# Semaphore counters rebased to start from one in the tower, norm, attention and FFN phases, with an initial raise before each phase

A Trainium2 kernel in raw Bass, reviewed for correctness before it was run.

## The reference

~~~python
import numpy as np
import jax
import jax.numpy as jnp
def _softmax(x, axis=-1):
    return jax.nn.softmax(x, axis=axis)
def _gelu(x):
    return jax.nn.gelu(x, approximate=True)
def _silu(x):
    return jax.nn.silu(x)
def _sigmoid(x):
    return jax.nn.sigmoid(x)
def _layernorm(x, axis=-1, eps=1e-05):
    m = jnp.mean(x, axis=axis, keepdims=True)
    v = jnp.var(x, axis=axis, keepdims=True)
    return (x - m) / jnp.sqrt(v + eps)
def _scatter_add(tgt, idx, src, axis=0):
    return tgt.at[idx].add(src)
def _segment_sum(src, seg, n):
    return jax.ops.segment_sum(src, seg, n)
kernel_name = 'mk_vit_tower_cls_d1_tok_img512_r4_ab0b83'
def setup_inputs(seed: int=0):
    np.random.seed(seed)
    _w = jnp.asarray
    def _rec_inputs():
        import jax
        import jax.numpy as jnp
        _rk = jax.random.key(seed)
        x = 7.57192e-06 + 1.00007 * jax.random.normal(jax.random.fold_in(_rk, 1), (64, 3, 224, 224), jnp.float32)
        cls_tok = 0.02 * jax.random.normal(jax.random.fold_in(_rk, 5), (1, 1, 128), jnp.float32)
        return (x, cls_tok)
    x, cls_tok = _rec_inputs()
    def _L0_tok_setup():
        import jax, jax.numpy as jnp
        import numpy as np
        DEPTH = 4
        HEADS = 8
        DIM = 128
        HID = 256
        P = 16
        IMG = 224
        GRID = IMG // P
        NPATCH = GRID * GRID
        NTOK = NPATCH + 1
        BATCH = 64
        EPS = 1e-05
        def layernorm(x, w, b):
            mu = jnp.mean(x, axis=-1, keepdims=True)
            var = jnp.mean(jnp.square(x - mu), axis=-1, keepdims=True)
            return (x - mu) * jax.lax.rsqrt(var + EPS) * w + b
        key = jax.random.key(seed)
        ks = jax.random.split(key, 12)
        s = 0.02
        inp = {'x': jax.random.normal(ks[0], (BATCH, 3, IMG, IMG), jnp.float32), 'conv_w': jax.random.normal(ks[1], (3 * P * P, DIM), jnp.float32) * s, 'conv_b': jnp.zeros((DIM,), jnp.float32), 'cls_token': jax.random.normal(ks[2], (1, 1, DIM), jnp.float32) * s, 'pos_embed': jax.random.normal(ks[3], (1, NTOK, DIM), jnp.float32) * s, 'ln1_w': jnp.ones((DEPTH, DIM), jnp.float32), 'ln1_b': jnp.zeros((DEPTH, DIM), jnp.float32), 'qkv_w': jax.random.normal(ks[4], (DEPTH, DIM, 3 * DIM), jnp.float32) * s, 'qkv_b': jnp.zeros((DEPTH, 3 * DIM), jnp.float32), 'proj_w': jax.random.normal(ks[5], (DEPTH, DIM, DIM), jnp.float32) * s, 'proj_b': jnp.zeros((DEPTH, DIM), jnp.float32), 'ln2_w': jnp.ones((DEPTH, DIM), jnp.float32), 'ln2_b': jnp.zeros((DEPTH, DIM), jnp.float32), 'fc1_w': jax.random.normal(ks[6], (DEPTH, DIM, HID), jnp.float32) * s, 'fc1_b': jnp.zeros((DEPTH, HID), jnp.float32), 'fc2_w': jax.random.normal(ks[7], (DEPTH, HID, DIM), jnp.float32) * s, 'fc2_b': jnp.zeros((DEPTH, DIM), jnp.float32), 'norm_w': jnp.ones((DIM,), jnp.float32), 'norm_b': jnp.zeros((DIM,), jnp.float32)}
        return inp
    _L0_tok_all = _L0_tok_setup()
    _L0_tok_in = {k: v for k, v in _L0_tok_all.items() if k in ('conv_w', 'conv_b', 'cls_token', 'pos_embed', 'ln1_w', 'ln1_b', 'qkv_w', 'qkv_b', 'proj_w', 'proj_b', 'ln2_w', 'ln2_b', 'fc1_w', 'fc1_b', 'fc2_w', 'fc2_b', 'norm_w', 'norm_b')}
    del _L0_tok_all
    def _L0_attn_setup():
        import jax, jax.numpy as jnp
        import numpy as np
        NUM_HEADS = 8
        TOPK_RATIO = 0.1
        key = jax.random.key(seed)
        ks = jax.random.split(key, 8)
        B, N, D = (1, 128, 128)
        f = lambda k, s, sc=1.0: jax.random.normal(k, s, dtype=jnp.float32) * sc
        return {'x': f(ks[0], (B, N, D)), 'Wq': f(ks[1], (D, D), 0.02), 'Wk': f(ks[2], (D, D), 0.02), 'Wv': f(ks[3], (D, D), 0.02), 'Wo': f(ks[4], (D, D), 0.02), 'pW1': f(ks[5], (64, 1), 0.5), 'pb1': jnp.zeros((64,), jnp.float32), 'pW2': f(ks[6], (1, 64), 0.5), 'pb2': jnp.zeros((1,), jnp.float32)}
    _L0_attn_all = _L0_attn_setup()
    _L0_attn_in = {k: v for k, v in _L0_attn_all.items() if k in ('Wq', 'Wk', 'Wv', 'Wo', 'pW1', 'pb1', 'pW2', 'pb2')}
    del _L0_attn_all
    def _L0_ffn_setup():
        import jax, jax.numpy as jnp
        import numpy as np
        from jax import lax
        N_HEADS = 8
        D_KEYS = 128
        HALF = D_KEYS // 2
        N_KEYS = 64
        TOP_K = 8
        D_MODEL = 128
        def _forward(queries, Wq, bq, keys, w_down, w_up):
            N, T, D = queries.shape
            x = queries.reshape(-1, D)
            q = (x @ Wq + bq).reshape(-1, N_HEADS, D_KEYS)
            q1, q2 = (q[..., :HALF], q[..., HALF:])
            s1 = jnp.einsum('bhc,hnc->bhn', q1, keys[:, 0])
            s2 = jnp.einsum('bhc,hnc->bhn', q2, keys[:, 1])
            s1t, i1 = lax.top_k(s1, TOP_K)
            s2t, i2 = lax.top_k(s2, TOP_K)
            all_scores = (s1t[..., :, None] + s2t[..., None, :]).reshape(-1, N_HEADS, TOP_K * TOP_K)
            all_idx = (i1[..., :, None] * N_KEYS + i2[..., None, :]).reshape(-1, N_HEADS, TOP_K * TOP_K)
            scores, best = lax.top_k(all_scores, TOP_K)
            indices = jnp.take_along_axis(all_idx, best, axis=-1)
            w_d = w_down[indices]
            w_u = w_up[indices]
            inner = jnp.einsum('bd,bhkd->bhk', x, w_d)
            vals = jax.nn.relu(inner) * jax.nn.softmax(scores, axis=-1)
            out = jnp.einsum('bhk,bhkd->bd', vals, w_u)
            return out.reshape(N, T, D)
        key = jax.random.key(seed)
        ks = jax.random.split(key, 6)
        N, T = (2, 256)
        queries = jax.random.normal(ks[0], (N, T, D_MODEL), dtype=jnp.float32)
        Wq = jax.random.normal(ks[1], (D_MODEL, N_HEADS * D_KEYS), dtype=jnp.float32) / np.sqrt(D_MODEL)
        bq = jnp.zeros((N_HEADS * D_KEYS,), dtype=jnp.float32)
        bound = 1.0 / np.sqrt(HALF)
        keys = jax.random.uniform(ks[2], (N_HEADS, 2, N_KEYS, HALF), dtype=jnp.float32, minval=-bound, maxval=bound)
        w_down = jax.random.normal(ks[3], (N_KEYS * N_KEYS, D_MODEL), dtype=jnp.float32) * 0.02
        w_up = jax.random.normal(ks[4], (N_KEYS * N_KEYS, D_MODEL), dtype=jnp.float32) * 0.02
        return {'queries': queries, 'Wq': Wq, 'bq': bq, 'keys': keys, 'w_down': w_down, 'w_up': w_up}
    _L0_ffn_all = _L0_ffn_setup()
    _L0_ffn_in = {k: v for k, v in _L0_ffn_all.items() if k in ('Wq', 'bq', 'keys', 'w_down', 'w_up')}
    del _L0_ffn_all
    return {'x': x, 'cls_tok': cls_tok, 'L0_tok_conv_w': _L0_tok_in['conv_w'], 'L0_tok_conv_b': _L0_tok_in['conv_b'], 'L0_tok_cls_token': _L0_tok_in['cls_token'], 'L0_tok_pos_embed': _L0_tok_in['pos_embed'], 'L0_tok_ln1_w': _L0_tok_in['ln1_w'], 'L0_tok_ln1_b': _L0_tok_in['ln1_b'], 'L0_tok_qkv_w': _L0_tok_in['qkv_w'], 'L0_tok_qkv_b': _L0_tok_in['qkv_b'], 'L0_tok_proj_w': _L0_tok_in['proj_w'], 'L0_tok_proj_b': _L0_tok_in['proj_b'], 'L0_tok_ln2_w': _L0_tok_in['ln2_w'], 'L0_tok_ln2_b': _L0_tok_in['ln2_b'], 'L0_tok_fc1_w': _L0_tok_in['fc1_w'], 'L0_tok_fc1_b': _L0_tok_in['fc1_b'], 'L0_tok_fc2_w': _L0_tok_in['fc2_w'], 'L0_tok_fc2_b': _L0_tok_in['fc2_b'], 'L0_tok_norm_w': _L0_tok_in['norm_w'], 'L0_tok_norm_b': _L0_tok_in['norm_b'], 'L0_attn_Wq': _L0_attn_in['Wq'], 'L0_attn_Wk': _L0_attn_in['Wk'], 'L0_attn_Wv': _L0_attn_in['Wv'], 'L0_attn_Wo': _L0_attn_in['Wo'], 'L0_attn_pW1': _L0_attn_in['pW1'], 'L0_attn_pb1': _L0_attn_in['pb1'], 'L0_attn_pW2': _L0_attn_in['pW2'], 'L0_attn_pb2': _L0_attn_in['pb2'], 'L0_ffn_Wq': _L0_ffn_in['Wq'], 'L0_ffn_bq': _L0_ffn_in['bq'], 'L0_ffn_keys': _L0_ffn_in['keys'], 'L0_ffn_w_down': _L0_ffn_in['w_down'], 'L0_ffn_w_up': _L0_ffn_in['w_up']}
def reference(x, cls_tok, L0_tok_conv_w, L0_tok_conv_b, L0_tok_cls_token, L0_tok_pos_embed, L0_tok_ln1_w, L0_tok_ln1_b, L0_tok_qkv_w, L0_tok_qkv_b, L0_tok_proj_w, L0_tok_proj_b, L0_tok_ln2_w, L0_tok_ln2_b, L0_tok_fc1_w, L0_tok_fc1_b, L0_tok_fc2_w, L0_tok_fc2_b, L0_tok_norm_w, L0_tok_norm_b, L0_attn_Wq, L0_attn_Wk, L0_attn_Wv, L0_attn_Wo, L0_attn_pW1, L0_attn_pb1, L0_attn_pW2, L0_attn_pb2, L0_ffn_Wq, L0_ffn_bq, L0_ffn_keys, L0_ffn_w_down, L0_ffn_w_up):
    import jax
    import jax.numpy as jnp
    def _L0_tok_ref(x, conv_w, conv_b, cls_token, pos_embed, ln1_w, ln1_b, qkv_w, qkv_b, proj_w, proj_b, ln2_w, ln2_b, fc1_w, fc1_b, fc2_w, fc2_b, norm_w, norm_b):
        import jax, jax.numpy as jnp
        import numpy as np
        DEPTH = 4
        HEADS = 8
        DIM = 128
        HID = 256
        P = 16
        IMG = 224
        GRID = IMG // P
        NPATCH = GRID * GRID
        NTOK = NPATCH + 1
        BATCH = 64
        EPS = 1e-05
        def layernorm(x, w, b):
            mu = jnp.mean(x, axis=-1, keepdims=True)
            var = jnp.mean(jnp.square(x - mu), axis=-1, keepdims=True)
            return (x - mu) * jax.lax.rsqrt(var + EPS) * w + b
        B = x.shape[0]
        hd = DIM // HEADS
        scale = hd ** (-0.5)
        patches = x.reshape(B, 3, GRID, P, GRID, P)
        patches = patches.transpose(0, 2, 4, 1, 3, 5).reshape(B, NPATCH, 3 * P * P)
        tok = patches @ conv_w + conv_b
        cls = jnp.broadcast_to(cls_token, (B, 1, DIM))
        h = jnp.concatenate([cls, tok], axis=1) + pos_embed
        for i in range(DEPTH):
            y = layernorm(h, ln1_w[i], ln1_b[i])
            qkv = (y @ qkv_w[i] + qkv_b[i]).reshape(B, NTOK, 3, HEADS, hd)
            qkv = qkv.transpose(2, 0, 3, 1, 4)
            q, k, v = (qkv[0], qkv[1], qkv[2])
            attn = jax.nn.softmax(jnp.einsum('bhnd,bhmd->bhnm', q, k) * scale, axis=-1)
            o = jnp.einsum('bhnm,bhmd->bhnd', attn, v)
            o = o.transpose(0, 2, 1, 3).reshape(B, NTOK, DIM)
            h = h + (o @ proj_w[i] + proj_b[i])
            y = layernorm(h, ln2_w[i], ln2_b[i])
            y = jax.nn.gelu(y @ fc1_w[i] + fc1_b[i], approximate=False)
            h = h + (y @ fc2_w[i] + fc2_b[i])
        return layernorm(h, norm_w, norm_b)
    def _L0_attn_ref(x, Wq, Wk, Wv, Wo, pW1, pb1, pW2, pb2):
        import jax, jax.numpy as jnp
        import numpy as np
        NUM_HEADS = 8
        TOPK_RATIO = 0.1
        B, N, D = x.shape
        H = NUM_HEADS
        dh = D // H
        def heads(y):
            return y.reshape(B, N, H, dh).transpose(0, 2, 1, 3)
        Q = heads(x @ Wq.T)
        K = heads(x @ Wk.T)
        V = heads(x @ Wv.T)
        alpha = jnp.einsum('bhnd,bhsd->bhns', Q, K) * dh ** 0.25
        mag = jnp.abs(alpha)
        hid = jax.nn.silu(jax.lax.stop_gradient(mag)[..., None] * pW1[:, 0] + pb1)
        phase = hid @ pW2[0] + pb2[0]
        re = alpha * jnp.cos(phase)
        im = alpha * jnp.sin(phase)
        babs = jnp.sqrt(re * re + im * im)
        probs = babs / (babs.sum(-1, keepdims=True) + 1e-08)
        k = max(1, int(TOPK_RATIO * N))
        tp, ti = jax.lax.top_k(probs, k)
        tp = tp / (tp.sum(-1, keepdims=True) + 1e-08)
        Vg = jax.vmap(jax.vmap(lambda v, i: v[i]))(V, ti)
        out = jnp.einsum('bhnk,bhnkd->bhnd', tp, Vg)
        out = out.transpose(0, 2, 1, 3).reshape(B, N, D)
        return out @ Wo.T
    def _L0_ffn_ref(queries, Wq, bq, keys, w_down, w_up):
        import jax, jax.numpy as jnp
        import numpy as np
        from jax import lax
        N_HEADS = 8
        D_KEYS = 128
        HALF = D_KEYS // 2
        N_KEYS = 64
        TOP_K = 8
        D_MODEL = 128
        def _forward(queries, Wq, bq, keys, w_down, w_up):
            N, T, D = queries.shape
            x = queries.reshape(-1, D)
            q = (x @ Wq + bq).reshape(-1, N_HEADS, D_KEYS)
            q1, q2 = (q[..., :HALF], q[..., HALF:])
            s1 = jnp.einsum('bhc,hnc->bhn', q1, keys[:, 0])
            s2 = jnp.einsum('bhc,hnc->bhn', q2, keys[:, 1])
            s1t, i1 = lax.top_k(s1, TOP_K)
            s2t, i2 = lax.top_k(s2, TOP_K)
            all_scores = (s1t[..., :, None] + s2t[..., None, :]).reshape(-1, N_HEADS, TOP_K * TOP_K)
            all_idx = (i1[..., :, None] * N_KEYS + i2[..., None, :]).reshape(-1, N_HEADS, TOP_K * TOP_K)
            scores, best = lax.top_k(all_scores, TOP_K)
            indices = jnp.take_along_axis(all_idx, best, axis=-1)
            w_d = w_down[indices]
            w_u = w_up[indices]
            inner = jnp.einsum('bd,bhkd->bhk', x, w_d)
            vals = jax.nn.relu(inner) * jax.nn.softmax(scores, axis=-1)
            out = jnp.einsum('bhk,bhkd->bd', vals, w_u)
            return out.reshape(N, T, D)
        return _forward(queries, Wq, bq, keys, w_down, w_up)
    h = _L0_tok_ref(x, L0_tok_conv_w, L0_tok_conv_b, L0_tok_cls_token, L0_tok_pos_embed, L0_tok_ln1_w, L0_tok_ln1_b, L0_tok_qkv_w, L0_tok_qkv_b, L0_tok_proj_w, L0_tok_proj_b, L0_tok_ln2_w, L0_tok_ln2_b, L0_tok_fc1_w, L0_tok_fc1_b, L0_tok_fc2_w, L0_tok_fc2_b, L0_tok_norm_w, L0_tok_norm_b)
    h = jnp.concatenate([jnp.broadcast_to(cls_tok, (h.shape[0], 1, h.shape[2])), h], axis=1)
    h = h + _L0_attn_ref(_layernorm(h, axis=-1), L0_attn_Wq, L0_attn_Wk, L0_attn_Wv, L0_attn_Wo, L0_attn_pW1, L0_attn_pb1, L0_attn_pW2, L0_attn_pb2)
    h = h + _L0_ffn_ref(_layernorm(h, axis=-1), L0_ffn_Wq, L0_ffn_bq, L0_ffn_keys, L0_ffn_w_down, L0_ffn_w_up)
    return h
_drawn_inputs = setup_inputs
def setup_inputs(seed=0):
    import zlib
    import numpy as np
    out = dict(_drawn_inputs(seed))
    spreads = {'L0_tok_conv_b': (0.0, 0.1),
     'L0_tok_ln1_w': (1.0, 0.6),
     'L0_tok_ln1_b': (0.0, 0.489),
     'L0_tok_qkv_b': (0.0, 0.1),
     'L0_tok_proj_b': (0.0, 0.1),
     'L0_tok_ln2_w': (1.0, 0.6),
     'L0_tok_ln2_b': (0.0, 0.667),
     'L0_tok_fc1_b': (0.0, 0.1),
     'L0_tok_fc2_b': (0.0, 0.1),
     'L0_tok_norm_w': (1.0, 0.2),
     'L0_tok_norm_b': (0.0, 0.1),
     'L0_attn_pb1': (0.0, 0.8),
     'L0_ffn_bq': (0.0, 0.8)}
    factors = {'cls_tok': 8.0,
     'L0_tok_cls_token': 8.0,
     'L0_attn_Wq': 5.531,
     'L0_attn_Wk': 5.282,
     'L0_attn_pW1': 8.0,
     'L0_attn_pW2': 8.0,
     'L0_ffn_Wq': 8.0,
     'L0_ffn_keys': 8.0,
     'L0_ffn_w_down': 8.0,
     'L0_ffn_w_up': 8.0}
    for name, (base, spread) in spreads.items():
        noise = np.random.default_rng([zlib.crc32(name.encode()), seed]).standard_normal(out[name].shape)
        drawn = base * np.exp(spread * noise) if base else spread * noise
        out[name] = jnp.asarray(drawn.astype(out[name].dtype))
    for name, factor in factors.items():
        out[name] = (out[name] * factor).astype(out[name].dtype)
    return out
~~~

## The kernel before

This version passed the check below.

Parts that the change does not touch are left out, as marked.

~~~python
from contextlib import ExitStack
import concourse.bass as bass
from concourse import mybir
ALU = mybir.AluOpType
ACT = mybir.ActivationFunctionType
AX = mybir.AxisListType
F32 = mybir.dt.float32
DIM = 128
HEADS = 8
HD = DIM // HEADS
HID = 256
PATCHES = 196
TOK = PATCHES + 1
C = 99
W = 2 * C
KC = 3 * 16 * 16 // 128
G = 4
EPS = 1e-5
QW, KW, VW, PW, F1W, F2W = 0, 256, 512, 640, 768, 1024
VB, PB, F2B = 1280, 1408, 1536
LN1W, LN1B, LN2W, LN2B, QB, KB, F1B = 1664, 1665, 1666, 1667, 1668, 1670, 1672
NW = 1674
class Count:
    def __init__(self, sem, per):
        self.sem, self.per = sem, per
    def after(self, it, k):
        return it * self.per + k
def build_tower(nc, ctx, B, DEPTH, x_in, base_in, convw_in, layer_in, h, ident):
    NG = B // G
    sb = lambda name, shape: ctx.enter_context(nc.sbuf_tensor(name, shape, F32))
    sem = lambda name: ctx.enter_context(nc.semaphore(name))
    XB = 3
    with ExitStack() as c2:
        xbuf = c2.enter_context(nc.sbuf_tensor("xbuf", [128, XB, KC, W], F32))
        convw = c2.enter_context(nc.sbuf_tensor("convw", [128, KC, DIM], F32))
        base = c2.enter_context(nc.sbuf_tensor("base", [C, 2, 2, DIM], F32))
        emb = [c2.enter_context(nc.psum_tensor(f"emb{i}", [C, 2, DIM], F32)) for i in range(2)]
        x_loaded = [sem(f"x_loaded{i}") for i in range(XB)]
        consts_loaded, x_pad, emb_done, emb_taken, base_done = (
            sem(n) for n in ("consts_loaded", "x_pad", "emb_done", "emb_taken", "base_done"))
        block = c2.enter_context(nc.Block())
        @block.sync
        def _(sp):
            sp.wait_ge(x_pad, 1)
            sp.dma_start(convw[:], convw_in).then_inc(consts_loaded, 16)
            sp.dma_start(base[:], base_in).then_inc(consts_loaded, 16)
            for i in range(B):
                if i >= XB:
                    sp.wait_ge(emb_done, i - XB + 1)
                sp.dma_start(xbuf[:, i % XB, :, 0:PATCHES], x_in[i]).then_inc(x_loaded[i % XB], 16)
        @block.tensor
        def _(pe):
            pe.wait_ge(consts_loaded, 32)
            for i in range(B):
                pe.wait_ge(x_loaded[i % XB], 16 * (i // XB + 1))
                if i >= 2:
# ... lines 57 to 71 left out
    with ExitStack() as c2:
        sb = lambda name, shape: c2.enter_context(nc.sbuf_tensor(name, shape, F32))
# ... lines 74 to 89 left out
        SC = [c2.enter_context(nc.psum_tensor(f"SC{i}", [C, 512], F32)) for i in range(2)]
        ST = [c2.enter_context(nc.psum_tensor(f"ST{i}", [C, 2, 512], F32)) for i in range(2)]
        WK = [c2.enter_context(nc.psum_tensor(f"WK{i}", [128, 512], F32)) for i in range(2)]
        uses = []
        for ln in ("ln1", "ln2"):
            for a in range(G // 2):
                uses.append((ln, a))
                if ln == "ln1":
                    uses += [("q0", a), ("q1", a), ("k0", a), ("k1", a), ("v", a)]
                else:
                    uses += [("f1_0", a), ("f1_1", a)]
            if ln == "ln1":
                for j in range(G + 1):
                    if j >= 1:
                        uses.append(("av", j - 1))
                    if j < G:
                        uses.append(("max", j))
                for a in range(G // 2):
                    uses += [("oT", a), ("proj", a)]
        uses += [("f2", a) for a in range(G // 2)]
        assert len(uses) % 2 == 0
        place = {u: (n % 2, n // 2) for n, u in enumerate(uses)}
        work_ready = [Count(sem(f"work_ready{b}"), len(uses) // 2) for b in range(2)]
        work_taken = [Count(sem(f"work_taken{b}"), len(uses) // 2) for b in range(2)]
        wts_loaded = sem("wts_loaded")
        filled = sem("filled")
        spare = sem("spare")
        stats_done = Count(sem("stats_done"), 2 * 2 * G)
        mv_done = Count(sem("mv_done"), 2)
        veps_done = Count(sem("veps_done"), 2)
        rstd_done = Count(sem("rstd_done"), 2)
        z_done = Count(sem("z_done"), 2 * G)
        bias_added = Count(sem("bias_added"), 2)
        scores_ready = Count(sem("scores_ready"), G * HEADS)
        max_done = Count(sem("max_done"), G * HEADS)
        st_ready = Count(sem("st_ready"), G * 4)
        exp_done = Count(sem("exp_done"), G * 4)
        av_done = Count(sem("av_done"), G * 3)
        rsum_done = Count(sem("rsum_done"), G)
        block = c2.enter_context(nc.Block())
        def steps(eng):
            with eng.Fori(0, DEPTH) as layer:
                eng.wait_ge(wts_loaded, layer * 16 + 16)
                eng.sem_inc(spare, 1)
                with eng.Fori(0, NG) as g:
                    yield layer * NG + g, g * G
        def ready(eng, it, use):
            b, n = place[use]
            eng.wait_ge(work_ready[b].sem, work_ready[b].after(it, n + 1))
            return WK[b]
        def taken(eng, it, use):
            b, n = place[use]
            eng.wait_ge(work_taken[b].sem, work_taken[b].after(it, n + 1))
        def free(eng, it, use):
            b, n = place[use]
            eng.wait_ge(work_taken[b].sem, work_taken[b].after(it, n))
            return WK[b]
        def signal_ready(use):
            return work_ready[place[use][0]].sem
        def signal_taken(use):
            return work_taken[place[use][0]].sem
        @block.sync
        def _(sp):
            lastb, lastn = place[("f2", G // 2 - 1)]
            with sp.Fori(0, DEPTH) as layer:
                for b in range(2):
                    sp.wait_ge(work_taken[b].sem, layer * (NG * work_taken[b].per))
                sp.dma_start(wts[:], layer_in[layer]).then_inc(wts_loaded, 16)
        @block.tensor
        def _(pe):
            pe.wait_ge(filled, 4)
            def norm_transposed(it, n, a):
                ps = free(pe, it, (f"ln{n + 1}", a))
                for j in (2 * a, 2 * a + 1):
                    pe.wait_ge(z_done.sem, z_done.after(it, n * G + j + 1))
                    for c in range(2):
                        mm = nc.tensor.transpose(ps[:, (j % 2) * W + c * C:(j % 2) * W + c * C + C], z[:, j, c, :], ident[0:C, 0:C])
                mm.then_inc(signal_ready((f"ln{n + 1}", a)), 1)
            def scores(it, j, hd):
                g, half = hd % 4, hd // 4
                u = j * HEADS + hd
                if u >= 2:
                    pe.wait_ge(max_done.sem, max_done.after(it, u - 1))
                if hd == 0 and j % 2 == 0:
                    for q in ("k0", "k1"):
                        taken(pe, it, (q, j // 2))
                for qc in range(2):
                    mm = nc.tensor.matmul(SC[u % 2][:, qc * W:qc * W + W],
                                          qT[32 * g:32 * g + HD, half, j, qc * C:qc * C + C],
                                          kT[32 * g:32 * g + HD, half, j, :], start=True, stop=True)
                mm.then_inc(scores_ready.sem, 1)
            def scores_t(it, j, p):
                u = j * 4 + p
                if u >= 2:
                    pe.wait_ge(exp_done.sem, exp_done.after(it, u - 1))
                if p == 0:
                    taken(pe, it, ("max", j))
# ... lines 187 to 194 left out
            def attend(it, j, p):
# ... lines 196 to 199 left out
                ps = WK[place[("av", j)][0]]
                pe.wait_ge(exp_done.sem, exp_done.after(it, 4 * j + p + 1))
                for hh in range(2):
                    hd = 2 * p + hh
# ... lines 204 to 214 left out
            for it, img in steps(pe):
# ... lines 216 to 230 left out
                for j in range(G + 1):
# ... lines 232 to 241 left out
                    if j < G:
                        ps = free(pe, it, ("max", j))
                        pe.wait_ge(max_done.sem, max_done.after(it, HEADS * (j + 1)))
                        for half in range(2):
                            for qc in range(2):
# ... lines 247 to 285 left out
        def _(act):
            def flat(t):
                return t.rearrange("p a b -> p (a b)")
            for it, img in steps(act):
                for a in range(G // 2):
# ... lines 291 to 298 left out
                for j in range(G):
                    for p in range(4):
                        u = 4 * j + p
                        act.wait_ge(st_ready.sem, st_ready.after(it, u + 1))
                        if j >= 1:
                            if p < 3:
                                act.wait_ge(av_done.sem, av_done.after(it, 3 * (j - 1) + p + 1))
                            else:
                                ready(act, it, ("av", j - 1))
# ... lines 308 to 321 left out
        def _(dve):
            nc.vector.memset(negmax[:], 0.0).then_inc(filled, 1)
            nc.vector.memset(vaug[:], 1.0).then_inc(filled, 1)
            def normalise(it, img, n):
# ... lines 326 to 328 left out
                for j in range(G):
                    for c in range(2):
                        dve.wait_ge(stats_done.sem, stats_done.after(it, 2 * G * n + 2 * j + c + 1))
                        dve.sem_inc(spare, 1)
                        agg = nc.vector.bn_aggr(mv[:, j, c, :], stats[:, j, c, :])
                agg.then_inc(mv_done.sem, 1)
                dve.wait_ge(rstd_done.sem, rstd_done.after(it, n + 1))
                for j in range(G):
                    for c in range(2):
# ... lines 338 to 340 left out
            def add_to_h(it, img, name, n, a):
                if a == 0:
                    dve.wait_ge(bias_added.sem, bias_added.after(it, n + 1))
                ps = ready(dve, it, (name, a))
                hp = h[:, bass.ds(img + 2 * a, 2), :, :].rearrange("p i c d -> p (i c d)")
                nc.vector.tensor_tensor(hp, hp, ps[0:C, :], ALU.add).then_inc(signal_taken((name, a)), 1)
            for it, img in steps(dve):
                dve.sem_inc(spare, 1)
                normalise(it, img, 0)
                for a in range(G // 2):
# ... lines 351 to 364 left out
                for j in range(G + 1):
                    if j < G:
                        for hd in range(HEADS):
                            u = j * HEADS + hd
                            g, half = hd % 4, hd // 4
                            dve.wait_ge(scores_ready.sem, scores_ready.after(it, u + 1))
                            if hd == 0 and j >= 2:
                                ready(dve, it, ("max", j - 2))
# ... lines 373 to 375 left out
                    if j >= 1:
                        ps = ready(dve, it, ("av", j - 1))
                        pv = ps[0:C, 0:2 * HEADS * (HD + 1)].rearrange("p (n e) -> p n e", e=HD + 1)
                        nc.vector.reciprocal(rsum[:].rearrange("p q h -> p (q h)"), pv[:, :, HD]).then_inc(rsum_done.sem, 1)
                        dve.wait_ge(rsum_done.sem, rsum_done.after(it, j))
                        nc.vector.tensor_tensor(o[:, j - 1].rearrange("p q (h e) -> p (q h) e", e=HD), pv[:, :, 0:HD],
                                                rsum[:].rearrange("p q (h e) -> p (q h) e", e=1).to_broadcast([C, 2 * HEADS, HD]),
# ... lines 383 to 390 left out
                taken(dve, it, ("proj", G // 2 - 1))
                dve.sem_inc(spare, 1)
                normalise(it, img, 1)
                for a in range(G // 2):
                    add_to_h(it, img, "f2", 1, a)
        @block.gpsimd
        def _(pool):
            nc.gpsimd.memset(neghalf[:], -0.5).then_inc(filled, 1)
            nc.gpsimd.memset(rstd[:], 0.0).then_inc(filled, 1)
            pool.wait_ge(filled, 4)
            for it, img in steps(pool):
                for n, col in ((0, PB), (1, F2B)):
                    pool.wait_ge(mv_done.sem, mv_done.after(it, n + 1))
                    pool.sem_inc(spare, 1)
                    nc.gpsimd.tensor_scalar(rstd[:], mv[:, :, :, 1], EPS, None, ALU.add).then_inc(veps_done.sem, 1)
                    pool.wait_ge(veps_done.sem, veps_done.after(it, n + 1))
                    nc.gpsimd.tensor_tensor(rstd[:], rstd[:], neghalf[:], ALU.pow).then_inc(rstd_done.sem, 1)
                    pool.wait_ge(z_done.sem, z_done.after(it, G * n + G))
                    pool.sem_inc(spare, 1)
                    hp = h[:, bass.ds(img, G), :, :].rearrange("p i c d -> p (i c) d")
                    nc.gpsimd.tensor_tensor(hp, hp, wts[0:C, col:col + 128].rearrange("p (n d) -> p n d", n=1)
                                            .to_broadcast([C, 2 * G, DIM]), ALU.add).then_inc(bias_added.sem, 1)
def build_norm(nc, B, normw_in, cls_in, h):
    with ExitStack() as ctx:
        sb = lambda name, shape: ctx.enter_context(nc.sbuf_tensor(name, shape, F32))
        sem = lambda name: ctx.enter_context(nc.semaphore(name))
        wb = sb("norm_wb", [C, 2, DIM])
        stats = sb("n_stats", [C, G, 2, 6])
        mv = sb("n_mv", [C, G, 2, 2])
        rstd = sb("n_rstd", [C, G, 2])
        neghalf = sb("n_neghalf", [C, G, 2])
        z = sb("n_z", [C, 2, G, 2, DIM])
        loaded, spare, filled, cls_stored = sem("norm_loaded"), sem("n_spare"), sem("n_filled"), sem("cls_stored")
        stats_done = Count(sem("n_stats_done"), 2 * G)
        mv_done = Count(sem("n_mv_done"), 1)
        veps_done = Count(sem("n_veps_done"), 1)
        rstd_done = Count(sem("n_rstd_done"), 1)
        z_done = Count(sem("n_z_done"), 1)
        scaled = Count(sem("n_scaled"), 1)
        shifted = Count(sem("n_shifted"), 1)
        block = ctx.enter_context(nc.Block())
        @block.sync
        def _(sp):
            sp.dma_start(wb[:], normw_in).then_inc(loaded, 16)
            sp.wait_ge(shifted.sem, B // G)
            sp.dma_start(h[C - 1:C, :, 1, :], cls_in).then_inc(cls_stored, 16)
            sp.wait_ge(cls_stored, 16)
        @block.vector
        def _(dve):
            dve.wait_ge(loaded, 16)
            with dve.Fori(0, B // G) as it:
                for j in range(G):
                    for c in range(2):
                        nc.vector.bn_stats(stats[:, j, c, :], h[:, it * G + j, c, :]).then_inc(stats_done.sem, 1)
                dve.wait_ge(stats_done.sem, stats_done.after(it, 2 * G))
                dve.sem_inc(spare, 1)
                for j in range(G):
                    for c in range(2):
                        agg = nc.vector.bn_aggr(mv[:, j, c, :], stats[:, j, c, :])
                agg.then_inc(mv_done.sem, 1)
                dve.wait_ge(rstd_done.sem, rstd_done.after(it, 1))
                for j in range(G):
                    for c in range(2):
                        zz = nc.vector.tensor_scalar(z[:, 0, j, c, :], h[:, it * G + j, c, :], mv[:, j, c, 0:1],
                                                     rstd[:, j, c:c + 1], ALU.subtract, ALU.mult)
                zz.then_inc(z_done.sem, 1)
                dve.wait_ge(z_done.sem, z_done.after(it, 1))
                row = lambda n: wb[:, n:n + 1, :].to_broadcast([C, 2 * G, DIM])
                nc.vector.tensor_tensor(z[:, 1].rearrange("p j c d -> p (j c) d"), z[:, 0].rearrange("p j c d -> p (j c) d"),
                                        row(0), ALU.mult).then_inc(scaled.sem, 1)
                dve.wait_ge(scaled.sem, scaled.after(it, 1))
                nc.vector.tensor_tensor(h[:, bass.ds(it * G, G), :, :].rearrange("p j c d -> p (j c) d"),
                                        z[:, 1].rearrange("p j c d -> p (j c) d"), row(1), ALU.add).then_inc(shifted.sem, 1)
        @block.gpsimd
        def _(pool):
            nc.gpsimd.memset(neghalf[:], -0.5).then_inc(filled, 1)
            pool.wait_ge(filled, 1)
            with pool.Fori(0, B // G) as it:
                pool.wait_ge(mv_done.sem, mv_done.after(it, 1))
                pool.sem_inc(spare, 1)
                nc.gpsimd.tensor_scalar(rstd[:], mv[:, :, :, 1], EPS, None, ALU.add).then_inc(veps_done.sem, 1)
                pool.wait_ge(veps_done.sem, veps_done.after(it, 1))
                nc.gpsimd.tensor_tensor(rstd[:], rstd[:], neghalf[:], ALU.pow).then_inc(rstd_done.sem, 1)
AQ, AK, AV, AO = 0, 128, 256, 384
AMASK = 640
ANW = 648
TOPK = W // 10
SEG = 2 * HEADS
def build_attention(nc, B, attw_in, h, ident):
    A = 2
    with ExitStack() as ctx:
        sb = lambda name, shape: ctx.enter_context(nc.sbuf_tensor(name, shape, F32))
        sem = lambda name: ctx.enter_context(nc.semaphore(name))
# ... lines 484 to 500 left out
        oT = sb("a_oT", [128, 2, W])
        SC = [ctx.enter_context(nc.psum_tensor(f"a_SC{i}", [C, 512], F32)) for i in range(2)]
        WT = [ctx.enter_context(nc.psum_tensor(f"a_WT{i}", [C, 512], F32)) for i in range(2)]
        OT = ctx.enter_context(nc.psum_tensor("a_OT", [128, 512], F32))
        PR = ctx.enter_context(nc.psum_tensor("a_PR", [C, 512], F32))
        WK = [ctx.enter_context(nc.psum_tensor(f"a_WK{i}", [128, 512], F32)) for i in range(2)]
        uses = ["z", "q", "k", "v"]
        place = {u: (n % 2, n // 2) for n, u in enumerate(uses)}
        work_ready = [Count(sem(f"a_work_ready{b}"), 2) for b in range(2)]
        work_taken = [Count(sem(f"a_work_taken{b}"), 2) for b in range(2)]
        loaded, spare, filled = sem("a_loaded"), sem("a_spare"), sem("a_filled")
        stats_done = Count(sem("a_stats_done"), 2 * A)
        mv_done = Count(sem("a_mv_done"), 1)
        veps_done = Count(sem("a_veps_done"), 1)
        rstd_done = Count(sem("a_rstd_done"), 1)
        z_done = Count(sem("a_z_done"), 1)
        scores_ready = Count(sem("a_scores_ready"), A * HEADS)
        mag_done = Count(sem("a_mag_done"), A * HEADS)
        found = Count(sem("a_found"), A * 3)
        cleared = Count(sem("a_cleared"), A * 4)
        coef_done = Count(sem("a_coef_done"), A * 7)
        wgt_done = Count(sem("a_wgt_done"), A)
        scaled = Count(sem("a_scaled"), A)
        wT_ready = Count(sem("a_wT_ready"), A * HEADS)
        wT_taken = Count(sem("a_wT_taken"), A * HEADS)
        av_done = Count(sem("a_av_done"), A * HEADS)
        oT_taken = Count(sem("a_oT_taken"), A)
        proj_ready = Count(sem("a_proj_ready"), A)
        added = Count(sem("a_added"), A)
        block = ctx.enter_context(nc.Block())
        steps = lambda eng: eng.Fori(0, B // A)
        def ready(eng, it, use):
            b, n = place[use]
            eng.wait_ge(work_ready[b].sem, work_ready[b].after(it, n + 1))
            return WK[b]
        def taken(eng, it, use):
            b, n = place[use]
            eng.wait_ge(work_taken[b].sem, work_taken[b].after(it, n + 1))
        def free(eng, it, use):
            b, n = place[use]
            eng.wait_ge(work_taken[b].sem, work_taken[b].after(it, n))
            return WK[b]
        def upto(eng, count, it, k):
            eng.wait_ge(count.sem, count.after(it, k))
        @block.sync
        def _(sp):
            sp.dma_start(wts[:], attw_in).then_inc(loaded, 16)
        @block.tensor
        def _(pe):
            pe.wait_ge(loaded, 16)
            with steps(pe) as it:
                ps = free(pe, it, "z")
                upto(pe, z_done, it, 1)
                for j in range(A):
                    for c in range(2):
                        mm = nc.tensor.transpose(ps[:, j * W + c * C:j * W + c * C + C], z[:, j, c, :], ident[0:C, 0:C])
                mm.then_inc(work_ready[place["z"][0]].sem, 1)
                taken(pe, it, "z")
                for name, col in (("q", AQ), ("k", AK)):
# ... lines 560 to 616 left out
        def _(act):
            act.wait_ge(loaded, 16)
            with steps(act) as it:
                ps = ready(act, it, "z")
                nc.scalar.copy(zT[:].rearrange("p a w -> p (a w)"), ps[:, 0:A * W]).then_inc(work_taken[place["z"][0]].sem, 1)
                ps = ready(act, it, "q")
                for hd in range(HEADS):
                    cp = nc.scalar.activation(qm[:, hd].rearrange("p a w -> p (a w)"), ps[:, 0:A * W], ACT.Identity,
                                              scale=wts[:, AMASK + hd:AMASK + hd + 1])
                cp.then_inc(work_taken[place["q"][0]].sem, 1)
                for j in range(A):
                    for hd in range(HEADS):
# ... lines 629 to 647 left out
        def _(dve):
            nc.vector.memset(v[:], 0.0).then_inc(filled, 1)
            dve.wait_ge(filled, 2)
            with steps(dve) as it:
                for j in range(A):
                    for c in range(2):
                        nc.vector.bn_stats(stats[:, j, c, :], h[:, it * A + j, c, :]).then_inc(stats_done.sem, 1)
                upto(dve, stats_done, it, 2 * A)
                dve.sem_inc(spare, 1)
                for j in range(A):
                    for c in range(2):
# ... lines 659 to 666 left out
                ps = ready(dve, it, "k")
                nc.vector.tensor_copy(kT[:].rearrange("p a w -> p (a w)"), ps[:, 0:A * W]).then_inc(work_taken[place["k"][0]].sem, 1)
                ps = ready(dve, it, "v")
                nc.vector.tensor_copy(v[:, :, :, 0:DIM].rearrange("p a c d -> p (a c) d"),
                                      ps[0:C, :].rearrange("p (n d) -> p n d", d=DIM)).then_inc(work_taken[place["v"][0]].sem, 1)
                for j in range(A):
                    upto(dve, mag_done, it, HEADS * (j + 1))
# ... lines 674 to 676 left out
                    lf = left[:, j % 2]
                    dve.sem_inc(spare, 1)
                    for r in range(3):
                        for s in range(SEG):
# ... lines 681 to 683 left out
                        if r == 2:
                            nc.vector.memset(top[:, :, TOPK:24], 0.0).then_inc(cleared.sem, 1)
                            upto(dve, cleared, it, 4 * j + 3)
                        dve.sem_inc(spare, 1)
                        for s in range(SEG):
                            mr = nc.vector.match_replace(lf[:, s, :], top[:, s, 8 * r:8 * r + 8], src[:, s, :], 0.0)
                        mr.then_inc(cleared.sem, 1)
                        upto(dve, cleared, it, 4 * j + r + 1 + (r == 2))
                        dve.sem_inc(spare, 1)
                        src = lf
                    steps_ = [
# ... lines 695 to 710 left out
                for j in range(A):
                    upto(dve, proj_ready, it, j + 1)
                    hp = h[:, bass.ds(it * A + j, 1), :, :].rearrange("p i c d -> p (i c d)")
                    nc.vector.tensor_tensor(hp, hp, PR[:, 0:2 * DIM], ALU.add).then_inc(added.sem, 1)
        @block.gpsimd
        def _(pool):
            nc.gpsimd.memset(neghalf[:], -0.5).then_inc(filled, 1)
            pool.wait_ge(filled, 2)
            with steps(pool) as it:
                upto(pool, mv_done, it, 1)
                pool.sem_inc(spare, 1)
                nc.gpsimd.tensor_scalar(rstd[:], mv[:, :, :, 1], EPS, None, ALU.add).then_inc(veps_done.sem, 1)
                upto(pool, veps_done, it, 1)
                nc.gpsimd.tensor_tensor(rstd[:], rstd[:], neghalf[:], ALU.pow).then_inc(rstd_done.sem, 1)
                for j in range(A):
                    upto(pool, wgt_done, it, j + 1)
                    nc.gpsimd.tensor_tensor(wgt[:], wgt[:], small[:, 5:6, :].rearrange("p o s -> p s o").to_broadcast([C, SEG, W]),
                                            ALU.mult).then_inc(scaled.sem, 1)
FK = 64
TK = 8
NP = 32
TG = 36
GROUPS = ((0, 32), (32, 64), (64, C))
UNIT = 16
def build_ffn(nc, B, ffnq_in, ffnk_in, ffnb_in, iota_in, wdown_in, wup_in, h, ident):
    BF16 = mybir.dt.bfloat16
    U32 = mybir.dt.uint32
    R = SEG * TK
    units = []
    for g, (t0, t1) in enumerate(GROUPS):
        for t in range(t0, t1, UNIT):
            units.append((g, t, min(t + UNIT, t1)))
    per_group = [sum(1 for u in units if u[0] == g) for g in range(len(GROUPS))]
    with ExitStack() as ctx:
        sb = lambda name, shape, dt=F32: ctx.enter_context(nc.sbuf_tensor(name, shape, dt))
        sem = lambda name: ctx.enter_context(nc.semaphore(name))
        bank = lambda name: ctx.enter_context(nc.psum_tensor(name, [128, 512], F32))
# ... lines 748 to 779 left out
        WK = [bank(f"f_WK{i}") for i in range(2)]
        IN = [bank(f"f_IN{i}") for i in range(2)]
        AA = [bank(f"f_AA{i}") for i in range(2)]
        OT = bank("f_OT")
        BK = OT[:, 256:512]
        SLOTS = (AA, IN)
        uses = ["z", "s0", "s1", "s2", "s3", "idx"]
        place = {u: (n % 2, n // 2) for n, u in enumerate(uses)}
        work_ready = [Count(sem(f"f_work_ready{b}"), 3) for b in range(2)]
        work_taken = [Count(sem(f"f_work_taken{b}"), 3) for b in range(2)]
        loaded, big_loaded, spare, filled = sem("f_loaded"), sem("f_big_loaded"), sem("f_spare"), sem("f_filled")
        comp_ready, comp_taken = sem("f_comp_ready"), sem("f_comp_taken")
        dve_step = Count(sem("f_dve_step"), 17)
        stats_done = Count(sem("f_stats_done"), 2)
        mv_done = Count(sem("f_mv_done"), 1)
        veps_done = Count(sem("f_veps_done"), 1)
        rstd_done = Count(sem("f_rstd_done"), 1)
        z_done = Count(sem("f_z_done"), 1)
        diff_done = Count(sem("f_diff_done"), 1)
        exp_done = Count(sem("f_exp_done"), 1)
        cols_done = Count(sem("f_cols_done"), 1)
        inner_ready = Count(sem("f_inner_ready"), 16)
        inner_taken = Count(sem("f_inner_taken"), 16)
        hot_done = Count(sem("f_hot_done"), len(GROUPS))
        hotc_done = Count(sem("f_hotc_done"), len(GROUPS))
        hotp_done = Count(sem("f_hotp_done"), 3 * len(GROUPS))
        aa_ready = [Count(sem(f"f_aa_ready{i}"), len(units[i::2])) for i in range(2)]
        aa_taken = [Count(sem(f"f_aa_taken{i}"), len(units[i::2])) for i in range(2)]
        out_ready = Count(sem("f_out_ready"), 1)
        out_taken = Count(sem("f_out_taken"), 1)
        back_ready = Count(sem("f_back_ready"), 1)
        added = Count(sem("f_added"), 1)
        def upto(eng, count, it, k):
            eng.wait_ge(count.sem, count.after(it, k))
        def ready(eng, it, use):
            b, n = place[use]
            upto(eng, work_ready[b], it, n + 1)
            return WK[b]
        def taken(eng, it, use):
            b, n = place[use]
            upto(eng, work_taken[b], it, n + 1)
        def free(eng, it, use):
            b, n = place[use]
            upto(eng, work_taken[b], it, n)
            return WK[b]
        with ExitStack() as c2:
            qt = c2.enter_context(nc.sbuf_tensor("f_qt", [FK, 2 * HEADS, DIM], F32))
            kt = c2.enter_context(nc.sbuf_tensor("f_kt", [FK, 2 * HEADS, FK], F32))
            bt = c2.enter_context(nc.sbuf_tensor("f_bt", [FK, 2 * HEADS, C], F32))
            numbers = c2.enter_context(nc.sbuf_tensor("f_numbers", [128, 128], F32))
            block = c2.enter_context(nc.Block())
            @block.sync
            def _(sp):
                sp.dma_start(qt[:], ffnq_in).then_inc(loaded, 16)
                sp.dma_start(kt[:], ffnk_in).then_inc(loaded, 16)
                sp.dma_start(bt[:], ffnb_in).then_inc(loaded, 16)
                sp.dma_start(numbers[:], iota_in).then_inc(big_loaded, 16)
                sp.dma_start(wd[:], wdown_in).then_inc(big_loaded, 16)
                sp.dma_start(wu[:], wup_in).then_inc(big_loaded, 16)
            @block.tensor
            def _(pe):
                pe.wait_ge(loaded, 48)
# ... lines 842 to 866 left out
        hotp = sb("f_hotp", [128, 2, 3, NP, TG], BF16)
        block = ctx.enter_context(nc.Block())
        @block.tensor
        def _(pe):
            pe.wait_ge(big_loaded, 48)
            with pe.Fori(0, B) as it:
                ps = free(pe, it, "z")
                upto(pe, z_done, it, 1)
# ... lines 875 to 911 left out
                for i in range(2):
                    upto(pe, aa_taken[i], it, aa_taken[i].per)
                for n in range(NP):
                    mm = nc.tensor.matmul(OT[:, 0:W], wu[:, n, :], act_in[:, n, :], start=(n == 0), stop=(n == NP - 1))
# ... lines 916 to 922 left out
        def _(act):
            with act.Fori(0, B) as it:
                ps = ready(act, it, "z")
                nc.scalar.copy(zT[:], ps[:, 0:W]).then_inc(work_taken[place["z"][0]].sem, 1)
                for n in range(NP // 2):
                    upto(act, inner_ready, it, n + 1)
# ... lines 929 to 937 left out
        def _(dve):
            V = nc.vector
            dve.wait_ge(filled, 2)
            dve.wait_ge(big_loaded, 48)
            with dve.Fori(0, B) as it:
                n_step = [0]
                def then(ins):
                    n_step[0] += 1
                    ins.then_inc(dve_step.sem, 1)
                    upto(dve, dve_step, it, n_step[0])
                    dve.sem_inc(spare, 1)
                for c in range(2):
                    V.bn_stats(stats[:, c, :], h[:, it, c, :]).then_inc(stats_done.sem, 1)
                upto(dve, stats_done, it, 2)
                dve.sem_inc(spare, 1)
                for c in range(2):
                    agg = V.bn_aggr(mv[:, c, :], stats[:, c, :])
# ... lines 955 to 959 left out
                for n in range(4):
                    c, f = n // 2, n % 2
                    ps = ready(dve, it, f"s{n}")
                    V.tensor_tensor(sc[:, c, 4 * f:4 * f + 4].rearrange("p h s k -> p (h s k)"), ps[0:C, :],
                                    bc[:, 512 * f:512 * f + 512], ALU.add).then_inc(work_taken[place[f"s{n}"][0]].sem, 1)
                taken(dve, it, "s2")
                taken(dve, it, "s3")
                dve.sem_inc(spare, 1)
                segs = [(c, hd, side) for c in range(2) for hd in range(HEADS) for side in range(2)]
                for c, hd, side in segs:
# ... lines 970 to 1015 left out
                then(V.tensor_tensor(rest[:, 1, 0:C], rest[:, 0, 0:C], part[:, 1, 0:C], ALU.subtract))
                V.tensor_copy(part[:, 2, 0:C], rest[:, 1, 0:C]).then_inc(work_taken[place["idx"][0]].sem, 1)
                taken(dve, it, "idx")
                def one_hots(g):
# ... lines 1020 to 1052 left out
                upto(dve, added, it, 1)
                dve.sem_inc(spare, 1)
                dve_step.used = n_step[0]
            assert dve_step.used == dve_step.per
        @block.gpsimd
        def _(pool):
            nc.gpsimd.memset(neghalf[:], -0.5).then_inc(filled, 1)
            pool.wait_ge(filled, 3)
            with pool.Fori(0, B) as it:
                upto(pool, mv_done, it, 1)
                pool.sem_inc(spare, 1)
                nc.gpsimd.tensor_scalar(rstd[:], mv[:, :, 1], EPS, None, ALU.add).then_inc(veps_done.sem, 1)
                upto(pool, veps_done, it, 1)
                nc.gpsimd.tensor_tensor(rstd[:], rstd[:], neghalf[:], ALU.pow).then_inc(rstd_done.sem, 1)
def build(nc, B, DEPTH, x_in, base_in, convw_in, layer_in, ident_in, normw_in, cls_in, attw_in, ffnq_in, ffnk_in, ffnb_in, iota_in, wdown_in, wup_in, out, stage=9):
    with ExitStack() as ctx:
        h = ctx.enter_context(nc.sbuf_tensor("h", [C, B, 2, DIM], F32))
        ident = ctx.enter_context(nc.sbuf_tensor("ident", [128, 128], F32))
        ident_loaded = ctx.enter_context(nc.semaphore("ident_loaded"))
        with nc.Block() as block:
            @block.sync
            def _(sp):
                sp.dma_start(ident[:], ident_in).then_inc(ident_loaded, 16)
                sp.wait_ge(ident_loaded, 16)
        with ExitStack() as c2:
            build_tower(nc, c2, B, DEPTH, x_in, base_in, convw_in, layer_in, h, ident)
        if stage >= 2:
# ... lines 1080 to 1083 left out
        with ExitStack() as c2:
            stored = c2.enter_context(nc.semaphore("stored"))
            block = c2.enter_context(nc.Block())
            @block.sync
            def _(sp):
# ... lines 1089 to 1094 left out
def lay_out(inputs, B):
    import numpy as np
    f = np.float32
    x = np.asarray(inputs["x"])[:B]
# ... lines 1099 to 1109 left out
    L = g("qkv_w").shape[0]
# ... lines 1111 to 1140 left out
    SH = 2 * HEADS
# ... lines 1142 to 1146 left out
    wu = q("w_up").reshape(FK, NP, 2, DIM).transpose(2, 0, 1, 3).reshape(128, NP, DIM)
    return {"ffnq_in": fq, "ffnk_in": fk, "ffnb_in": fb, "iota_in": iota, "wdown_in": np.ascontiguousarray(wd),
            "wup_in": np.ascontiguousarray(wu), "normw_in": normw, "cls_in": cls, "attw_in": at, "x_in": x, "base_in": np.ascontiguousarray(base), "convw_in": np.ascontiguousarray(cw),
            "layer_in": wt, "ident_in": np.eye(128, dtype=f)}
def kernel(**inputs):
    import concourse.bacc as bacc
    from concourse.bass_utils import run_bass_kernel_spmd
    B = inputs["x"].shape[0]
    arrays = lay_out(inputs, B)
    nc = bacc.Bacc("TRN2", target_bir_lowering=False, num_devices=1)
    aps = {name: nc.dram_tensor(name, a.shape, mybir.dt.from_np(a.dtype), kind="ExternalInput").ap()
           for name, a in arrays.items()}
    out = nc.dram_tensor("out", (B, W, DIM), F32, kind="ExternalOutput").ap()
    build(nc, B, inputs["L0_tok_qkv_w"].shape[0], out=out, **aps)
    return run_bass_kernel_spmd(nc, [arrays], core_ids=[0]).results[0]["out"]
~~~

## The change

Every counting semaphore of the four phases should begin its life at one instead of zero, so that a wait for "nothing done yet" is a real wait on a value that was raised. `Count.after` adds the offset in a single place, and a class list collects the counters as they are made. `start(nc)` raises each collected counter once from GpSimd, in a block of its own, before the phase's working block opens. The two waits that computed their target by hand now go through `after`.

~~~diff
--- before.py
+++ after.py
@@ -20,12 +20,21 @@
 VB, PB, F2B = 1280, 1408, 1536
 LN1W, LN1B, LN2W, LN2B, QB, KB, F1B = 1664, 1665, 1666, 1667, 1668, 1670, 1672
 NW = 1674
 class Count:
+    made = []
     def __init__(self, sem, per):
         self.sem, self.per = sem, per
+        Count.made.append(self)
     def after(self, it, k):
-        return it * self.per + k
+        return it * self.per + (k + 1)
+def start(nc):
+    with nc.Block() as block:
+        @block.gpsimd
+        def _(pool):
+            for count in Count.made:
+                pool.sem_inc(count.sem, 1)
+    Count.made.clear()
 def build_tower(nc, ctx, B, DEPTH, x_in, base_in, convw_in, layer_in, h, ident):
     NG = B // G
     sb = lambda name, shape: ctx.enter_context(nc.sbuf_tensor(name, shape, F32))
     sem = lambda name: ctx.enter_context(nc.semaphore(name))
@@ -125,8 +134,9 @@
         st_ready = Count(sem("st_ready"), G * 4)
         exp_done = Count(sem("exp_done"), G * 4)
         av_done = Count(sem("av_done"), G * 3)
         rsum_done = Count(sem("rsum_done"), G)
+        start(nc)
         block = c2.enter_context(nc.Block())
         def steps(eng):
             with eng.Fori(0, DEPTH) as layer:
                 eng.wait_ge(wts_loaded, layer * 16 + 16)
@@ -152,9 +162,9 @@
         def _(sp):
             lastb, lastn = place[("f2", G // 2 - 1)]
             with sp.Fori(0, DEPTH) as layer:
                 for b in range(2):
-                    sp.wait_ge(work_taken[b].sem, layer * (NG * work_taken[b].per))
+                    sp.wait_ge(work_taken[b].sem, work_taken[b].after(layer * NG, 0))
                 sp.dma_start(wts[:], layer_in[layer]).then_inc(wts_loaded, 16)
         @block.tensor
         def _(pe):
             pe.wait_ge(filled, 4)
@@ -427,13 +437,14 @@
         rstd_done = Count(sem("n_rstd_done"), 1)
         z_done = Count(sem("n_z_done"), 1)
         scaled = Count(sem("n_scaled"), 1)
         shifted = Count(sem("n_shifted"), 1)
+        start(nc)
         block = ctx.enter_context(nc.Block())
         @block.sync
         def _(sp):
             sp.dma_start(wb[:], normw_in).then_inc(loaded, 16)
-            sp.wait_ge(shifted.sem, B // G)
+            sp.wait_ge(shifted.sem, shifted.after(B // G, 0))
             sp.dma_start(h[C - 1:C, :, 1, :], cls_in).then_inc(cls_stored, 16)
             sp.wait_ge(cls_stored, 16)
         @block.vector
         def _(dve):
@@ -526,8 +537,9 @@
         av_done = Count(sem("a_av_done"), A * HEADS)
         oT_taken = Count(sem("a_oT_taken"), A)
         proj_ready = Count(sem("a_proj_ready"), A)
         added = Count(sem("a_added"), A)
+        start(nc)
         block = ctx.enter_context(nc.Block())
         steps = lambda eng: eng.Fori(0, B // A)
         def ready(eng, it, use):
             b, n = place[use]
@@ -808,8 +820,9 @@
         out_ready = Count(sem("f_out_ready"), 1)
         out_taken = Count(sem("f_out_taken"), 1)
         back_ready = Count(sem("f_back_ready"), 1)
         added = Count(sem("f_added"), 1)
+        start(nc)
         def upto(eng, count, it, k):
             eng.wait_ge(count.sem, count.after(it, k))
         def ready(eng, it, use):
             b, n = place[use]
~~~

## The check

The check is the build for the chip, then a run in the instruction-level simulator with its race detector on. The run must end, and the outputs must be finite and agree with the reference within bounds. The ways it can end:

A. it passes
B. a data race: two accesses to the same memory (SBUF, PSUM or DRAM) that nothing orders, a PSUM bank conflict among them
C. a semaphore race: a wait that different increments can meet, or an increment or clear that is not ordered with a wait and can change what the wait sees
D. deadlock or hang: instructions wait on each other for ever, whether the build finds the cycle, the simulator stops, or the run times out
E. NaN or inf turns up in an output or on the way
F. wrong values: finite, but they differ from the reference by more than the check allows
G. a read of memory that was never written or still holds another tile's data, or an access out of bounds
H. the build refuses the kernel: no space, an operand or instruction that the hardware rules do not allow, or a check of the builder such as low-precision accumulation
I. the chip stops the program with an error

## The review, before the run

The arithmetic of the schedule is unchanged if three things hold. Every counter must be raised exactly once, every wait must move up by exactly one, and the raise must be ordered before the phase's own increments and waits.

**Which counters are raised.** `Count.made.append(self)` runs in the constructor, and `start(nc)` sits after the last constructor of each phase: `rsum_done` in the tower, `shifted` in the norm, `added` in attention and in the FFN. By the visible constructors that gives 16, 7, 22 and 26 counters. `Count.made.clear()` runs after the block has closed, so a phase never raises its predecessor's freed semaphores. It is also safe if the engine body is emitted only at block exit. The patch embedding uses plain semaphores and makes no counter.

**Waits that bypass `after`.** Two waits on a counter's `.sem` with a raw number were rewritten.
- The weight load waits for `work_taken[b].after(layer * NG, 0)`. There are 32 uses per step, so `per` is 16 and NG is 16. Layer 0 waits for 1, which the raise supplies. Layer 1 waits for 257, which is the raise plus all 256 increments of layer 0.
- `shifted.after(B // G, 0)` is 17, and the semaphore ends at 1 + 16.

The other raw waits in view are on `filled`, `loaded`, `big_loaded`, `wts_loaded`, `consts_loaded`, `cls_stored` and similar semaphores. These are not counters and are not raised. `ready`, `taken`, `free` and `upto` all go through `after`. A raw wait in the omitted lines would be one short, but no visible code uses that style.

**First trip.** `free` for the first use of a bank waits for 1, which the raise meets. `ready` for n = 0 waits for 2, the raise plus one producer increment. Guards such as `if u >= 2` skip the same waits as before. In `dve_step`, step 17 of trip 63 waits for 63·17 + 18 = 1089, which equals 1 + 64·17. No wait exceeds the final total.

**Order of the raise.** This place deserves the least trust. GpSimd alone has a body in the new block, while PE, ACT, DVE and SP go on to wait on and increment the same semaphores. If block exit did not hold engines without a body, a producer running ahead could stand in for the missing raise, which would be a semaphore race.

The passing version already depends on the exit barrier. Attention's DVE reads `h` after the norm phase's SP DMA of `cls_in`, with no wait of its own on SP. The final SP store reads `h` after the FFN's main block, whose visible bodies are PE, ACT, DVE and GpSimd. Both need an all-engine barrier at block exit.

The Trainium skill ("PSUM — Partial Sum Buffer") warns that a sequencer-only increment does not signal completion of earlier engine work. The raise publishes no engine work, so that hazard does not apply.

**Several incrementers on one semaphore.** `work_taken` is indexed by bank rather than by consumer, so its increments were already chained through PE's `free`. GpSimd's raise precedes that chain. At layer 0, SP's wait for 1 cannot race later increments, because every engine's `steps` first waits for `wts_loaded`.

**Semaphore reuse across phases.** Earlier phases already reuse or retire semaphores and then increment from several engines at the head of the next block. Any clear is therefore already ordered before that point.

**Ranges and expressions.** The largest target rises from 2048 to 2049 (`max_done`). `(layer * NG) * per + 1` has the same form as the existing `(layer * NG + g) * per + k`. `k + 1` is an integer even where `(r == 2)` is added.

**DMA counts.** No visible counter is incremented by a DMA, so no multiple-of-16 count is disturbed.

**Data, layout, numerics.** No tile, bank, shape or instruction operand changes. The nested-block question is closed too, since `start` closes its block before the working block is entered.

Chances: A 89%, B 2%, C 4%, D 3%, E 0.2%, F 0.5%, G 0.3%, H 0.8%, I 0.2%.

Forecast: A.

## The result

The version passed the check.

## Which parts matter

Each of these was run through the same check:

- the change without its part at lines 156 to 156 (from `sp.wait_ge(work_taken[b].sem, layer * (NG * work_taken[b].per))`) of the kernel before: failed with a data race ("RaceCondition: Single-core race (core 0) / WRITE(wts) without proper synchronization with prior op READ(wts) which is Pool instruction #118, but this WRITE is only synchronized with Pool instructions through #117. The current op is SDMA packets on HWDGE queue of SP (qSPDynamicHW) engines 0,1,2,3,4,5,6,7,8,9,10,11,12,13,14,15 (#68 on engine 0). / Prior Instruction I-2508 :  PL TensorTensor out=[dt.float32@h_set:R[Pool_tmp_2495][[16384, 99], [1, 1024]]] in=[dt.float32@h_set:R[Pool_tmp_2495][[16384, 99], [1, 1024]], dt.float32@wts_set+1536:[[1674, 99], [0, ")
- the change without its part at lines 435 to 435 (from `sp.wait_ge(shifted.sem, B // G)`) of the kernel before: failed with a data race ("RaceCondition: Single-core race (core 0) / WRITE(h) without proper synchronization with prior op READ(h) which is DVE instruction #7116, but this WRITE is only synchronized with DVE instructions through #7114. The current op is SDMA packets on HWDGE queue of SP (qSPDynamicHW) engines 0,1,2,3,4,5,6,7,8,9,10,11,12,13,14,15 (#72 on engine 0). / Prior Instruction I-2579 : DVE BNStats out=[dt.float32@n_stats_set+6:[[48, 99], [1, 6]]] in=[dt.float32@h_set:R[DVE_tmp_2584][[16384, 99], [1, 128]]]  update:S[n_stats_done]++1")

## Why

The change moves the origin of every counter from zero to one. The points to check are that each counter is raised once, that each wait on it moves up by one, and that the raise precedes all other traffic.

**The hand-written wait for weights.** This place and the next are decided by runs. The tower lists 32 uses per step, so `work_taken[b].per` is 16. NG is also 16, so one layer gives 256 increments per bank. With the raise, the semaphore reads 257 at the end of layer 0, and `work_taken[b].after(layer * NG, 0)` asks for 257 at layer 1.

Left at `layer * (NG * work_taken[b].per)`, the wait asks for 256 and passes one release early. The release missed on each bank is its last use of the layer: `("f2", 0)` on bank 0 and `("f2", 1)` on bank 1. DVE takes those uses only after `dve.wait_ge(bias_added.sem, ...)`, so the missed releases are the ones that prove GpSimd finished its second bias add.

The run without this part failed with "WRITE(wts) without proper synchronization with prior op READ(wts)". The read named there is a Pool TensorTensor at `wts_set+1536`, and 1536 is `F2B`.

**The hand-written wait in the norm.** `shifted` starts at 1 and gains 16, and `shifted.after(B // G, 0)` asks for 17. Left at `B // G`, it asks for 16 and passes after 15 trips. The class-token DMA then writes `h[C - 1:C, :, 1, :]` while the sixteenth trip still uses `h`.

The run without this part reports the write of `h` against a BNStats whose output is `n_stats_set+6`. That offset is the slot for j = 0, c = 1. The statistics for c = 0 come just before it and touch nothing the DMA writes, so c = 1 is the first read of the trip that conflicts.

**The remaining waits.** Every other visible wait on a counter goes through `after`, so `return it * self.per + (k + 1)` moves them together. Missing that offset everywhere would let every such wait pass one event early, as the two runs show for single waits (not run).

**The raise.** `start(nc)` stands after the last visible counter of each phase, so all 16, 7, 22 and 26 visible counters are in `Count.made`. Without it, SP's wait on `work_taken[b].after(layer * NG, 0)` at layer 0 asks for 1 on a semaphore that is incremented only after the weights are loaded. SP loads the weights after that wait, and every engine's `steps` waits for `wts_loaded`, so the kernel would hang (not run). Without `Count.made.clear()`, a later phase would raise semaphores of an earlier one (not run).

**Order of the raise.** The raise has its own `with nc.Block() as block:`, closed before the working block opens. The kernel before already relied on a block's end holding engines that have no body in it. One case is the final SP store, which reads `h` after the FFN's main block, whose visible bodies are PE, ACT, DVE and GpSimd. The whole version passed with the race detector on.

**Not settled.** No run moves the raises into the working block or gives the raise to another engine, so whether the separate block is strictly needed is not shown. The edits to `after` and `start` were not tested apart. Waits on the omitted lines are known to be consistent only through the pass.

## On a chip

The pass leaves open whether the chip orders GpSimd's raises before the other engines' first waits exactly as the simulator does; that rests on the end-of-block behaviour, which the code relies on and nothing shown describes for hardware. The Trainium skill ("PSUM — Partial Sum Buffer") says a sequencer-only increment does not show that earlier engine work has completed, but these raises publish no engine work. No chip run is shown.

## The review in hindsight

The forecast was right. What decided it was the search for waits that bypass `after`, worked out in numbers: "Layer 1 waits for 257, which is the raise plus all 256 increments of layer 0", and 17 for `shifted`. The two runs with a part left out confirm that at each of these places one missed increment becomes a race.

The review put its least trust in the order of the raise and closed that doubt with an argument from the code: the earlier passing version already needed engines without a body to be held at the end of a block. Of its two cases, only the final SP store bears on an engine without a body, since attention's DVE has a body in the norm block. The store is sound support, though the two left-out runs test different places.

One step is weaker than it reads. "Any clear is therefore already ordered before that point" reasons about semaphore clears that no visible line shows. The review also gave the correct totals for the two rewritten waits without saying which access would be exposed if they had stayed as they were. `F2B` behind `bias_added`, and the last trip's reads of `h`, could both have been named from the code.

## What to carry to other kernels

When the origin of a semaphore count moves, list every wait on that semaphore and look first for targets computed by hand outside the shared helper. A wait that is one short does not itself block for longer: it can pass one event early, and both runs above show the result as a data race at the end of a layer or loop. For each such wait, work out the last increment it must include and name the read or write that increment protects.
